# A change to a kernel

A Trainium2 kernel in raw Bass. Each change is traced through the code before it is run; then its result is given, and at the end why.

## The inputs

From the reference program:

~~~python
kernel_name = 'mk_hybrid_d2_jaxref_r8_d91d5f'
~~~

The reference program's inputs, by name, type and shape:

~~~text
L0_attn_a_x: float32 [32, 256, 128]
L0_attn_a_Wq: float32 [128, 128]
L0_attn_a_bq: float32 [128]
L0_attn_a_Wk: float32 [128, 128]
L0_attn_a_bk: float32 [128]
L0_attn_a_Wv: float32 [128, 128]
L0_attn_a_bv: float32 [128]
L0_attn_a_rel_emb: float32 [16, 511]
L0_attn_b_qkv_w: float32 [384, 128]
L0_attn_b_qkv_b: float32 [384]
L0_attn_b_out_w: float32 [128, 128]
L0_attn_b_out_b: float32 [128]
L0_ffn_Wg: float32 [8, 128]
L0_ffn_ln_scale: float32 [8, 128]
L0_ffn_ln_bias: float32 [8, 128]
L0_ffn_W1: float32 [8, 128, 32]
L0_ffn_b1: float32 [8, 32]
L0_ffn_W2: float32 [8, 32, 128]
L0_ffn_b2: float32 [8, 128]
L1_attn_a_Wq: float32 [128, 128]
L1_attn_a_bq: float32 [128]
L1_attn_a_Wk: float32 [128, 128]
L1_attn_a_bk: float32 [128]
L1_attn_a_Wv: float32 [128, 128]
L1_attn_a_bv: float32 [128]
L1_attn_a_Wo: float32 [128, 128]
L1_attn_a_bo: float32 [128]
L1_attn_a_rel_emb: float32 [257, 8]
L1_attn_b_w_qkv: float32 [3072, 128]
L1_attn_b_w_out: float32 [128, 1024]
L1_ffn_w_shared_in: float32 [128, 256]
L1_ffn_w_shared_out: float32 [128, 128]
L1_ffn_w1_shared: float32 [128, 256]
L1_ffn_w2: float32 [8, 128, 128]
L1_ffn_w_gate: float32 [128, 8]
L1_ffn_gate_bias: float32 [8]
~~~

## The kernel

This version passes the check below. Parts that the changes do not touch are left out, as marked.

~~~python
import numpy as np
import concourse.bass as bass
from concourse import mybir
from contextlib import ExitStack
F32 = mybir.dt.float32
BF16 = mybir.dt.bfloat16
ALU = mybir.AluOpType
ACT = mybir.ActivationFunctionType
AX = mybir.AxisListType
P = 128
D = 128
SEQ = 256
TPB = SEQ // P
NH = 16
DH = D // NH
PAD = 8
VW = 32
GH = P // VW
NG = NH // GH
# ... lines 20 to 24 left out
def chain(engine, sem, base):
    done = [0]
    def step(instruction):
        done[0] += 1
        instruction.then_inc(sem, 1)
    def settle(but=0):
        engine.wait_ge(sem, base + (done[0] - but))
    return step, settle, lambda: done[0]
def core(nc, ctx, n_batches):
    tiles = TPB * n_batches
    sb = lambda name, shape: ctx.enter_context(nc.sbuf_tensor(name, shape, F32))
    return {
        "nc": nc, "batches": n_batches, "tiles": tiles,
# ... lines 38 to 42 left out
        "ident": sb("ident", [P, P]),
        "psum": ctx.enter_context(nc.psum_tensor("banks", [P, 8, 512], F32)),
    }
def load_steps(c, ctx, x_dram, ident_dram):
# ... lines 47 to 49 left out
    sem = nc.alloc_semaphore
    x_loaded = [sem(f"x_loaded{k}") for k in range(n_chunks)]
    ident_loaded, zeroed, stats_done, moments_done = sem("ident_loaded"), sem("zeroed"), sem("l_stats"), sem("l_mom")
    stats = ctx.enter_context(nc.sbuf_tensor("l_stats_sb", [P, 8, 6], F32))
    def issue(sp):
# ... lines 55 to 57 left out
        sp.dma_start(c["ident"][:, :], ident_dram).then_inc(ident_loaded, 16)
# ... lines 59 to 121 left out
def store_stage(c, out_dram):
    nc = c["nc"]
    with nc.cleanup_on_exit(), ExitStack() as ctx:
        stored = nc.alloc_semaphore("stored")
# ... lines 126 to 134 left out
def later(n, by=1):
    return not isinstance(n, int) or n >= by
def each_pair(engine, count, unit):
    for u in range(2):
        unit(u, u)
    with engine.Fori(1, count // 2) as pair:
        for u in range(2):
            unit(pair * 2 + u, u)
def normalise(engine, c, xh, n, scale, tiles=TPB):
    for t in range(tiles):
        tile = bass.ds(n * tiles + t, 1)
        ins = engine.tensor_scalar(xh[:, t, :], c["x"][:, tile, :].rearrange("p a d -> p (a d)"),
                                      c["moments"][:, tile, 0], scale[:, tile], ALU.subtract, ALU.mult)
    return ins
def normalise_by_pool(pool, nc, c, xh, n, scale, centred, tiles=TPB):
    here = bass.ds(n * tiles, tiles)
    wide = lambda t: t.rearrange("p (t o) -> p t o", o=1).broadcast_to([P, tiles, D])
    nc.gpsimd.tensor_tensor(xh[:, :, :], c["x"][:, here, :], wide(c["moments"][:, here, 0]), ALU.subtract).then_inc(centred, 1)
    pool.wait_ge(centred, n + 1)
    return nc.gpsimd.tensor_tensor(xh[:, :, :], xh[:, :, :], wide(scale[:, here]), ALU.mult)
# ... lines 155 to 157 left out
    sb = lambda name, shape: ctx.enter_context(nc.sbuf_tensor(tag + name, shape, F32))
# ... lines 159 to 184 left out
def attention_bias_stage(c, w, x_dram, ident_dram):
    nc = c["nc"]
    scale = -1.0 / float(np.sqrt(DH))
    DEPTH = 4
    with nc.cleanup_on_exit(), ExitStack() as ctx:
        sb = lambda name, shape, dt=F32: ctx.enter_context(nc.sbuf_tensor("a_" + name, shape, dt))
        sem = lambda n: nc.alloc_semaphore("a_" + n)
        wq, wk, wv, bv = (sb(n, [P, D]) for n in ("wq", "wk", "wv", "bv"))
        bqk, zero = sb("bqk", [P, 2]), sb("zero", [P, 2])
        bias = sb("bias", [P, NH, TPB, SEQ])
        xh = sb("xh", [P, TPB, D])
        xt = sb("xt", [P, 2, SEQ])
        qk = sb("qk", [P, 2, SEQ])
        rest = sb("rest", [P, 2, SEQ])
        parts = sb("parts", [P, 3, 2, SEQ], BF16)
        stack = sb("stack", [P, 2, 2, NH, SEQ], BF16)
# ... lines 201 to 207 stand in the diff
        att = sb("att", [P, TPB, D])
        fresh, summed, added, add, measure, close = updater(c, ctx, "a_")
# ... lines 210 to 222 stand in the diff
        block = ctx.enter_context(nc.Block())
        @block.sync
        def _(sp):
            issue_loads(sp)
            for dst, src in ((wq, w["wq"]), (wk, w["wk"]), (wv, w["wv"]), (bv, w["bv"]), (bqk, w["bqk"])):
                sp.dma_start(dst[:, :], src).then_inc(weights, 16)
            for g in range(NG):
# ... lines 230 to 235 stand in the diff
            sp.wait_ge(cleared, 1)
            stack_up(0, 0)
            sp.wait_ge(preset, 4)
            stack_up(1, 1)
            each_pair(sp, c["batches"], lambda n, u: stack_up(n + 2, u))
            sp.wait_ge(stacked, STACK * (c["batches"] + 2))
        @block.gpsimd
        def _(pool):
# ... lines 244 to 248 left out
            def split(n):
                pool.wait_ge(qk_sb, n + 1)
                if later(n):
                    pool.wait_ge(stacked, STACK * n)
                step, settle, steps = chain(pool, pool_chain, n * 2)
                hi, mid, lo = (parts[:, k] for k in range(3))
                step(nc.gpsimd.tensor_tensor(hi, qk[:, :, :], zero[:, :].rearrange("p (a o) -> p a o", o=1).broadcast_to([P, 2, SEQ]), ALU.add))
                settle()
# ... lines 257 to 268 stand in the diff
            act.wait_ge(weights, 16 * 5)
            nc.scalar.mul(bqk[:, 0:1], bqk[:, 0:1], scale).then_inc(bq_ready, 1)
            def copy_xt(n, u):
                act.wait_ge(xt_ps, n + 1)
                if later(n, 2):
                    act.wait_ge(v_ps, n - 1)
                nc.scalar.activation(xt[:, u], ps_xt, ACT.Copy).then_inc(xt_sb, 1)
            def copy_qk(n):
                act.wait_ge(qk_ps, n + 1)
                if later(n):
                    act.wait_ge(parts_done, n)
# ... lines 280 to 300 stand in the diff
                    act.wait_ge(f_ps, n)
                nc.scalar.activation(ot[:, g, :], ps_o[:, g % 2, (g // 2) * SEQ:(g // 2 + 1) * SEQ],
# ... lines 303 to 330 stand in the diff
            take_moments(dve)
            take_rstd(dve)
            def norm(n):
                if later(n):
                    dve.wait_ge(xt_ps, n)
                normalise(nc.vector, c, xh, n, c["rstd"]).then_inc(xh_done, 1)
            def copy_v(n, u):
                dve.wait_ge(v_ps, n + 1)
                if later(n, 2):
                    dve.wait_ge(av_done, NG * (n - 1))
                nc.vector.tensor_tensor(va[:, u, :, :, 0:DH],
                                        ps_v.rearrange("p (t h d) -> p t h d", t=TPB, h=NH),
                                        bvb, ALU.add).then_inc(v_sb, 1)
            bvb = bv[:, :].rearrange("p (o h d) -> p o h d", o=1, h=NH).broadcast_to([P, TPB, NH, DH])
            def maxima(n, s):
# ... lines 346 to 365 stand in the diff
                step(nc.vector.reciprocal(rec[:, :], outs[:, :, DH]))
                settle()
                nc.vector.tensor_tensor(att[:, :, :].rearrange("p t (h d) -> p (t h) d", d=DH), outs[:, :, 0:DH],
                                                rec[:, :].rearrange("p (a o) -> p a o", o=1).broadcast_to([P, TPB * NH, DH]), ALU.mult).then_inc(f_done, 1)
            def finish(n, step, settle):
                dve.wait_ge(f_done, n + 1)
                close(dve, n, step, settle, att[:, :, :])
            def batch(n, u):
# ... lines 374 to 381 stand in the diff
                        divide(n - 1, step, settle)
                    if s == 5 and later(n):
                        dve.wait_ge(f_done, n)
                        add(n - 1, att[:, :, :])
                    if s in (6, 7, 8) and later(n):
                        dve.wait_ge(summed, n)
                        measure(dve, n - 1, step, settle, s - 6)
                    if s == 12:
                        copy_v(n + 1, 1 - u)
# ... lines 391 to 396 left out
            dve.wait_ge(bias_in, 16 * NG)
            for g in range(NG):
                group = bias[:, g * GH:(g + 1) * GH]
                nc.vector.tensor_scalar(group, group, -1.0, None, ALU.mult).then_inc(bias_neg, 1)
            dve.wait_ge(bias_neg, NG)
            maxima(0, 0)
            maxima(0, 1)
            each_pair(dve, c["batches"], batch)
            last = c["batches"] - 1
            step, settle, steps = chain(dve, dve_chain, last * 3)
# ... lines 407 to 409 left out
        def _(pe):
            def transpose_x(n):
# ... lines 412 to 415 left out
                if later(n, 3):
                    pe.wait_ge(f_done, n - 2)
                for t in range(TPB):
                    ins = nc.tensor.transpose(ps_xt[:, t * P:(t + 1) * P], xh[:, t, :], c["ident"][:, :])
# ... lines 420 to 426 left out
            def project_v(n, u):
# ... lines 428 to 430 left out
                if later(n, 2):
                    pe.wait_ge(f_done, n - 1)
# ... lines 433 to 435 left out
            def scores(n, u, s):
                h = n * NH + s
                if s == 0:
                    pe.wait_ge(stacked, STACK * (n + 1))
                if s >= 2 or later(n):
                    pe.wait_ge(m_done, h - 1)
                for qt in range(TPB):
                    ins = nc.tensor.matmul(ps_s[:, s % 2, qt * SEQ:(qt + 1) * SEQ], stack[:, u, 0, s, qt * P:(qt + 1) * P],
# ... lines 444 to 460 stand in the diff
                    pe.wait_ge(o_done, n * NG + g - 1)
                for kt in range(TPB):
                    for j in range(GH):
                        ins = nc.tensor.matmul(ps_o[j * VW:(j + 1) * VW, g % 2, (g // 2) * SEQ:(g // 2 + 1) * SEQ],
                                               va[:, u, kt, g * GH + j, :], pt[:, g % 2, j, kt, :],
                                               start=kt == 0, stop=kt == TPB - 1, tile_position=(0, j * VW))
                ins.then_inc(av_done, 1)
            def transpose_out(n):
                pe.wait_ge(o_done, NG * (n + 1))
# ... lines 470 to 472 left out
                for t in range(TPB):
                    for g in range(NG):
                        ins = nc.tensor.transpose(ps_f[:, t, g * P:(g + 1) * P], ot[:, g, t * P:(t + 1) * P], c["ident"][:, :])
                ins.then_inc(f_ps, 1)
            def batch(n, u):
                for s in range(NH):
                    scores(n, u, s + 3) if s + 3 < NH else scores(n + 1, 1 - u, s + 3 - NH)
                    transpose_p(n, s)
                    if s == 1 and later(n):
                        values(n - 1, 1 - u, NG - 1)
                    if s == 3 and later(n):
                        transpose_out(n - 1)
                    if s == 5:
                        transpose_x(n + 2)
                    if s == 7:
                        project_qk(n + 2, u)
                    if s == 11:
                        project_v(n + 1, 1 - u)
                    if s in (5, 9, 13):
                        values(n, u, (s - 5) // 4)
# ... lines 493 to 502 left out
            each_pair(pe, c["batches"], batch)
            last = c["batches"] - 1
            values(last, last % 2, NG - 1)
            transpose_out(last)
CH = 64
NC = NH * CH // P
NPIECE = 12
def causal_attention_stage(c, w):
    nc = c["nc"]
    scale = -1.0 / float(np.sqrt(CH))
    DEPTH = 4
    with nc.cleanup_on_exit(), ExitStack() as ctx:
        sb = lambda name, shape, dt=F32: ctx.enter_context(nc.sbuf_tensor("c_" + name, shape, dt))
        sem = lambda n: nc.alloc_semaphore("c_" + n)
# ... lines 517 to 523 left out
        sc, prob = sb("sc", [P, DEPTH, P + SEQ]), sb("prob", [P, DEPTH, P + SEQ])
        nmax, total, share = (sb(n, [P, DEPTH, TPB]) for n in ("nmax", "total", "share"))
        pt = sb("pt", [P, 4, P + SEQ])
        ot = sb("ot", [P, NC, SEQ])
        fresh, summed, added, add, measure, close = updater(c, ctx, "c_")
        ps_s, ps_t, ps_o, ring = c["psum"][:, 0:2], c["psum"][:, 2:4], c["psum"][:, 4:6], c["psum"][:, 6:8]
# ... lines 530 to 532 left out
        weights, preset, dve_chain = (sem(n) for n in ("weights", "preset", "dve_chain"))
        xh_done, xt_ps, xt_sb, piece_ps, act_pieces, dve_pieces = (
            sem(n) for n in ("xh_done", "xt_ps", "xt_sb", "piece_ps", "act_pieces", "dve_pieces"))
        passed, s_ready, m_done, e_done, inverted, n_done, t_done, ce_done, co_done, av_done, o_done, y_ps = (
            sem(n) for n in ("passed", "s_ready", "m_done", "e_done", "inverted", "n_done", "t_done", "ce_done", "co_done",
                             "av_done", "o_done", "y_ps"))
# ... lines 539 to 550 left out
        def copy_piece(copy, n, u, i):
            bank = piece_bank(i)
            if i < 8:
# ... lines 554 to 556 left out
                for j in range(2):
                    rows = slice(j * CH, (j + 1) * CH)
                    ins = nc.scalar.mul(q[rows, u, j, two, :].rearrange("p c t -> p (c t)"), bank[rows], scale)
# ... lines 560 to 563 left out
        def _(act):
            take_roots(act)
            def copy_xt(n):
# ... lines 567 to 569 left out
                nc.scalar.activation(xt[:, :], ps_xt, ACT.Copy).then_inc(xt_sb, 1)
            def piece(n, u, i):
                act.wait_ge(piece_ps, NPIECE * n + i + 1)
                if i == 0 and later(n, 2):
                    act.wait_ge(s_ready, NH * (n - 1))
                if i == 8 and later(n, 2):
                    act.wait_ge(av_done, NC * (n - 1))
                copy_piece(lambda out, in_: nc.scalar.activation(out, in_, ACT.Copy), n, u, i).then_inc(act_pieces, 1)
            def exps(n, s):
                h, at = n * NH + s, s % DEPTH
                act.wait_ge(m_done, h + 1)
                if s >= DEPTH or later(n):
                    act.wait_ge(t_done, h + 1 - DEPTH)
                for t, span in SPAN:
                    ins = nc.scalar.activation(prob[:, at, span], sc[:, at, span], ACT.Exp, bias=nmax[:, at, t:t + 1],
                                               scale=-1.0, accum_out=total[:, at, t:t + 1])
                ins.then_inc(e_done, 1)
            def copy_pt(n, s):
                act.wait_ge(t_done, n * NH + s + 1)
                ch = s // 2
                if ch >= 2 or later(n):
                    act.wait_ge(av_done, n * NC + ch - 1)
                nc.scalar.activation(pt[:, s % 4, :], ps_t[:, s % 2, 0:P + SEQ], ACT.Copy).then_inc(co_done, 1)
            def copy_out(n, ch):
                act.wait_ge(av_done, n * NC + ch + 1)
                if ch == 0 and later(n):
                    act.wait_ge(y_ps, n)
                nc.scalar.activation(ot[:, ch, :], ps_o[:, ch % 2, 0:SEQ], ACT.Copy).then_inc(o_done, 1)
# ... lines 598 to 601 left out
            exps(0, 0)
            def batch(n, u):
                for s in range(NH):
                    exps(n, s + 1) if s + 1 < NH else exps(n + 1, 0)
                    if s == 1:
                        copy_xt(n + 1)
                    if s >= 2 and s % 2 == 0 and s - 2 < NPIECE:
                        piece(n + 1, 1 - u, s - 2)
                    if s == 0 and later(n):
                        copy_pt(n - 1, NH - 1)
                        copy_out(n - 1, NC - 2)
                    if s == 2 and later(n):
                        copy_out(n - 1, NC - 1)
                    if s % 2 == 0 and s:
                        copy_pt(n, s - 1)
                    if s % 2 == 0 and s >= 4:
                        copy_out(n, s // 2 - 2)
            each_pair(act, c["batches"], batch)
            last = c["batches"] - 1
            copy_pt(last, NH - 1)
# ... lines 622 to 624 left out
        def _(dve):
# ... lines 626 to 630 left out
            def piece(n, u, i):
                dve.wait_ge(piece_ps, NPIECE * n + i + 1)
                if i == 1 and later(n, 2):
                    dve.wait_ge(s_ready, NH * (n - 1))
                if i == 9 and later(n, 2):
                    dve.wait_ge(av_done, NC * (n - 1))
                copy_piece(nc.vector.tensor_copy, n, u, i).then_inc(dve_pieces, 1)
            def maxima(n, s):
                h, at = n * NH + s, s % DEPTH
                dve.wait_ge(s_ready, h + 1)
                if s >= DEPTH or later(n):
                    dve.wait_ge(e_done, h + 1 - DEPTH)
                dve.sem_inc(passed, 1)
                for t, span in SPAN:
                    in1 = mask[:, P:SEQ] if t == 0 else mask[:, :]
                    ins = nc.vector.tensor_tensor_reduce(
                        out=sc[:, at, span], in0=ps_s[:, s % 2, span], in1=in1, scale=1.0, scalar=BIG, op0=ALU.add,
                        op1=ALU.min, accum_out=nmax[:, at, t:t + 1])
                ins.then_inc(m_done, 1)
            def invert(n, s):
                at = s % DEPTH
                dve.wait_ge(e_done, n * NH + s + 1)
                nc.vector.reciprocal(share[:, at, :], total[:, at, :]).then_inc(inverted, 1)
            def divide(n, s):
                at = s % DEPTH
                dve.wait_ge(inverted, n * NH + s + 1)
                for t, span in SPAN:
                    ins = nc.vector.tensor_scalar(prob[:, at, span], prob[:, at, span], share[:, at, t:t + 1], None, ALU.mult)
                ins.then_inc(n_done, 1)
            def copy_pt(n, s):
                dve.wait_ge(t_done, n * NH + s + 1)
                ch = s // 2
                if ch >= 2 or later(n):
                    dve.wait_ge(av_done, n * NC + ch - 1)
                nc.vector.tensor_copy(pt[:, s % 4, :], ps_t[:, s % 2, 0:P + SEQ]).then_inc(ce_done, 1)
# ... lines 666 to 674 left out
            def batch(n, u):
                step, settle, steps = chain(dve, dve_chain, (n - 1) * 2)
                for s in range(NH):
                    invert(n, s)
                    maxima(n, s + 2) if s + 2 < NH else maxima(n + 1, s + 2 - NH)
                    divide(n, s)
                    if s == 0:
                        norm(n + 1)
                    if s >= 3 and s % 2 and s - 2 < NPIECE:
                        piece(n + 1, 1 - u, s - 2)
                    if s % 2:
                        copy_pt(n, s - 1)
                    if s == 4 and later(n):
                        add_result(n - 1)
                    if s in (6, 8, 10) and later(n):
                        dve.wait_ge(summed, n)
                        measure(dve, n - 1, step, settle, s // 2 - 3)
            each_pair(dve, c["batches"], batch)
            last = c["batches"] - 1
            step, settle, steps = chain(dve, dve_chain, last * 2)
# ... lines 695 to 699 left out
        def _(pe):
            def transpose_x(n):
# ... lines 702 to 704 left out
                for t in range(TPB):
                    ins = nc.tensor.transpose(ps_xt[:, t * P:(t + 1) * P], xh[:, t, :], c["ident"][:, :])
                ins.then_inc(xt_ps, 1)
            def piece(n, i):
# ... lines 709 to 713 left out
                if i < 8:
                    for j in range(2):
                        at = (i // 2 * 2 + j) * P
                        ins = nc.tensor.matmul(bank[:, j * SEQ:(j + 1) * SEQ], (wk if i % 2 else wq)[:, at:at + P], xt[:, :],
# ... lines 718 to 722 left out
            def scores(n, u, s):
# ... lines 724 to 727 left out
                if s >= 2 or later(n):
                    pe.wait_ge(m_done, h - 1)
# ... lines 730 to 732 left out
                ins.then_inc(s_ready, 1)
            def transpose_p(n, s):
                pe.wait_ge(n_done, n * NH + s + 1)
                if s >= 2 or later(n):
                    pe.wait_ge(co_done if s % 2 else ce_done, n * (NH // 2) + s // 2)
                for i in range(3):
                    ins = nc.tensor.transpose(ps_t[:, s % 2, i * P:(i + 1) * P], prob[:, s % DEPTH, i * P:(i + 1) * P], c["ident"][:, :])
                ins.then_inc(t_done, 1)
            def values(n, u, ch):
                pe.wait_ge(ce_done, n * (NH // 2) + ch + 1)
                pe.wait_ge(co_done, n * (NH // 2) + ch + 1)
# ... lines 744 to 746 left out
                if ch >= 2 or later(n):
                    pe.wait_ge(o_done, n * NC + ch - 1)
                if ch == 1 and later(n):
                    pe.wait_ge(summed, n)
                for t in range(TPB):
                    for j in range(2):
                        head = 2 * ch + j
                        queries = slice(0, SEQ) if t == 0 else slice(P, SEQ)
                        weights_t = pt[:, head % 4, 0:SEQ] if t == 0 else pt[:, head % 4, SEQ:SEQ + P]
                        ins = nc.tensor.matmul(ps_o[j * CH:(j + 1) * CH, ch % 2, queries], v[:, u, t, head * CH:(head + 1) * CH],
                                               weights_t, start=t == 0, stop=t == TPB - 1, tile_position=(0, j * CH))
                ins.then_inc(av_done, 1)
            def project_out(n):
                pe.wait_ge(o_done, NC * (n + 1))
# ... lines 761 to 771 left out
            def batch(n, u):
                for s in range(NH):
                    scores(n, u, s + 3) if s + 3 < NH else scores(n + 1, 1 - u, s + 3 - NH)
                    transpose_p(n, s)
                    if s == 0:
                        transpose_x(n + 1)
                    if s == 1 and later(n):
                        values(n - 1, 1 - u, NC - 1)
                    if s >= 1 and s - 1 < NPIECE:
                        piece(n + 1, s - 1)
                    if s == 3 and later(n):
                        project_out(n - 1)
                    if s >= 3 and s % 2:
                        values(n, u, (s - 3) // 2)
# ... lines 786 to 789 left out
def gated_expert_stage(c, w, tag, out_dram=None):
# ... lines 791 to 794 left out
    with nc.cleanup_on_exit(), ExitStack() as ctx:
        sb = lambda name, shape, dt=F32: ctx.enter_context(nc.sbuf_tensor(tag + name, shape, dt))
        sem = lambda n: nc.alloc_semaphore(tag + n)
# ... lines 798 to 803 left out
        logit, prob, left, cand, pick1, pick2 = (sb(n, [P, BT, NE]) for n in ("logit", "prob", "left", "cand", "pick1", "pick2"))
# ... lines 805 to 809 left out
        weights, stored, rstd_done, centred, dve_chain, gate_chain = (
            sem(n) for n in ("weights", "stored", "rstd_done", "centred", "dve_chain", "gate_chain"))
        xh_done, xt_ps, xt_sb, logit_ps, logit_sb, exp_in, exp_out, ab_ps, gate_sb, hid_done, so_ps, r_ps, r_used, weighed = (
            sem(n) for n in ("xh_done", "xt_ps", "xt_sb", "logit_ps", "logit_sb", "exp_in", "exp_out", "ab_ps", "gate_sb",
# ... lines 814 to 837 left out
                    ins = nc.tensor.transpose(ps_xt[:, t * P:(t + 1) * P], xh[:, t, :], c["ident"][:, :])
# ... lines 839 to 897 left out
        def _(act):
            take_roots(act)
            def copy_xt(n, u):
# ... lines 901 to 903 left out
                nc.scalar.activation(xt[:, u], ps_xt, ACT.Copy).then_inc(xt_sb, 1)
# ... lines 905 to 909 left out
            def exp(n):
                act.wait_ge(exp_in, n + 1)
                nc.scalar.activation(prob[:, :, :], logit[:, :, :], ACT.Exp).then_inc(exp_out, 1)
# ... lines 913 to 921 left out
        def _(dve):
            take_rstd(dve)
            dve.sem_inc(rstd_done, 1)
# ... lines 925 to 930 left out
            def gate_front(n, g_step, g_settle):
# ... lines 932 to 936 left out
                nc.vector.tensor_tensor(logit[:, :, :], logit[:, :, :], wide(peak[:, :]), ALU.subtract).then_inc(exp_in, 1)
            def gate_back(n, u, i, g_step, g_settle):
# ... lines 939 to 955 left out
                else:
                    nc.vector.tensor_tensor(weight[:, u, :, :], prob[:, :, :], pick1[:, :, :], ALU.mult).then_inc(weighed, 1)
# ... lines 958 to 1002 left out
BT = 4
BTOK = BT * P
NE = 8
# ... lines 1006 to 1018 left out
def expert_stage(c, w, tag):
    nc = c["nc"]
    blocks = c["tiles"] // BT
    with nc.cleanup_on_exit(), ExitStack() as ctx:
        sb = lambda name, shape, dt=F32: ctx.enter_context(nc.sbuf_tensor(tag + name, shape, dt))
        sem = lambda n: nc.alloc_semaphore(tag + n)
# ... lines 1025 to 1041 left out
        weights, rstd_done, centred, fold_ps, ready, w_chain, dve_chain = (
            sem(n) for n in ("weights", "rstd_done", "centred", "fold_ps", "ready", "w_chain", "dve_chain"))
        xh_done, xt_ps, xt_sb, h_ps, logit_ps, h_sb, picked_done, pick_ps, pick_sb, mask_ps, masked_done, y_ps = (
            sem(n) for n in ("xh_done", "xt_ps", "xt_sb", "h_ps", "logit_ps", "h_sb", "picked_done", "pick_ps", "pick_sb",
# ... lines 1046 to 1067 left out
                    ins = nc.tensor.transpose(ps_xt[:, t * P:(t + 1) * P], xh[:, t, :], c["ident"][:, :])
# ... lines 1069 to 1086 left out
                    ins = nc.tensor.transpose(ps_pick[0:NE, t * P:(t + 1) * P], picked[:, t, :], c["ident"][:, :])
# ... lines 1088 to 1129 left out
        def _(act):
            take_roots(act)
            def copy_xt(n, u):
# ... lines 1133 to 1135 left out
                nc.scalar.activation(xt[:, u], ps_xt, ACT.Copy).then_inc(xt_sb, 1)
            def ahead(n, u):
# ... lines 1138 to 1148 left out
                nc.scalar.activation(pick32[:, u, :], ps_pick[0:NE, :], ACT.Copy).then_inc(pick_sb, 1)
# ... lines 1150 to 1154 left out
        def _(dve):
            take_rstd(dve)
            dve.sem_inc(rstd_done, 1)
# ... lines 1158 to 1189 left out
            def unit(n, u):
# ... lines 1191 to 1195 left out
                else:
                    dve.sem_inc(dve_chain, MEASURE_STEPS)
# ... lines 1198 to 1204 left out
def linear_attention_stage(c, w):
    nc = c["nc"]
    with nc.cleanup_on_exit(), ExitStack() as ctx:
        sb = lambda name, shape, dt=F32: ctx.enter_context(nc.sbuf_tensor("b_" + name, shape, dt))
        sem = lambda n: nc.alloc_semaphore("b_" + n)
# ... lines 1210 to 1228 left out
        weights, preset, cleared, rstd_done, centred, dve_chain, measure_chain, pool_chain, kept = (
            sem(n) for n in ("weights", "preset", "cleared", "rstd_done", "centred", "dve_chain", "measure_chain", "pool_chain", "kept"))
        xh_done, xt_ps, xt_sb, qk_ps, v_ps, raw_done, qk_sb, v_sb, kn_sum, kn_done, kv_ps, parts_done, stacked = (
            sem(n) for n in ("xh_done", "xt_ps", "xt_sb", "qk_ps", "v_ps", "raw_done", "qk_sb", "v_sb", "kn_sum", "kn_done",
                             "kv_ps", "parts_done", "stacked"))
        s_ready, m_done, av_done, o_done, f_ps, f_done, at_ps, at_sb, y_ps, y_used = (
            sem(n) for n in ("s_ready", "m_done", "av_done", "o_done", "f_ps", "f_done", "at_ps", "at_sb", "y_ps", "y_used"))
# ... lines 1236 to 1242 left out
        def _(sp):
# ... lines 1244 to 1256 left out
            sp.wait_ge(stacked, STACK * (c["batches"] + 2))
        @block.gpsimd
        def _(pool):
# ... lines 1260 to 1271 left out
            def split(n, u):
                pool.wait_ge(qk_sb, n + 1)
                step, settle, steps = chain(pool, pool_chain, n * 2)
                hi, mid, lo = (parts[:, u, k] for k in range(3))
                step(nc.gpsimd.tensor_tensor(hi, qk[:, :, :], zero[:, :].rearrange("p (a o) -> p a o", o=1).broadcast_to([P, 2, SEQ]), ALU.add))
                settle()
                nc.gpsimd.tensor_tensor(rest[:, :, :], qk[:, :, :], hi, ALU.subtract)
                step(nc.gpsimd.tensor_tensor(mid, qk[:, :, :], hi, ALU.subtract))
                settle()
                if later(n):
                    pool.wait_ge(stacked, STACK * n)
                if later(n, 2):
                    pool.wait_ge(s_ready, STEPS * (n - 1))
                nc.gpsimd.tensor_tensor(lo, rest[:, :, :], mid, ALU.subtract).then_inc(parts_done, 1)
            split(0, 0)
            split(1, 1)
            def batch(n, u):
                norm(n + 2)
                split(n + 2, u)
            each_pair(pool, c["batches"], batch)
        @block.scalar
        def _(act):
            take_roots(act)
            def copy_xt(n, u):
# ... lines 1296 to 1298 left out
                nc.scalar.activation(xt[:, u], ps_xt, ACT.Copy).then_inc(xt_sb, 1)
            def relu_qk(n):
# ... lines 1301 to 1304 left out
                nc.scalar.activation(raw[:, 1, :], ps_qk[:, SEQ:2 * SEQ], ACT.Relu, bias=bqk[:, 1:2]).then_inc(raw_done, 1)
            def keep(n, u):
                act.wait_ge(qk_sb, n + 1)
                if later(n, 2):
                    act.wait_ge(av_done, NG * (n - 1))
                nc.scalar.activation(late_q[:, u], qk[:, 0, P:SEQ], ACT.Copy).then_inc(kept, 1)
            def copy_out(n, g):
                act.wait_ge(av_done, n * NG + g + 1)
                if g == 0 and later(n):
                    act.wait_ge(f_ps, n)
                nc.scalar.activation(ot[:, g, :], ps_o[:, g % 2, (g // 2) * SEQ:(g // 2 + 1) * SEQ],
                                     ACT.Copy).then_inc(o_done, 1)
            def copy_att(n):
# ... lines 1318 to 1320 left out
                nc.scalar.activation(att_t[:, :], ps_at, ACT.Copy).then_inc(at_sb, 1)
            def batch(n, u):
                keep(n + 1, 1 - u)
                copy_xt(n + 2, u)
                copy_out(n, 0)
                relu_qk(n + 2)
                copy_out(n, 1)
                if later(n):
                    copy_att(n - 1)
                copy_out(n, 2)
                copy_out(n, 3)
# ... lines 1332 to 1340 left out
        def _(dve):
            take_rstd(dve)
            dve.sem_inc(rstd_done, 1)
# ... lines 1344 to 1351 left out
            def natural(n, u):
                dve.wait_ge(v_ps, n + 1)
                if later(n, 2):
                    dve.wait_ge(av_done, NG * (n - 1))
# ... lines 1356 to 1362 left out
            def state(n, u):
                dve.wait_ge(kv_ps, n + 1)
                nc.vector.tensor_tensor(kv[:, u, :], ps_kv, own[:, :], ALU.mult).then_inc(m_done, 1)
            def mask(n, s):
                dve.wait_ge(s_ready, n * STEPS + s + 1)
                if s >= 4:
                    dve.wait_ge(av_done, n * NG + s // 2 - 1)
                elif s % 2 == 0 and later(n):
                    dve.wait_ge(av_done, n * NG + s // 2 - 1)
                nc.vector.tensor_tensor(am[:, s % 4].rearrange("p h t q -> p (h t) q"),
                                        ps_slot[:, s % 3].rearrange("p (b q) -> p b q", q=P), every_block, ALU.mult).then_inc(m_done, 1)
            def divide(n, step, settle):
                outs = ps_f.rearrange("p t (h v) -> p (t h) v", v=VW)
                dve.wait_ge(f_ps, n + 1)
# ... lines 1377 to 1397 left out
            def batch(n, u):
                for s in range(SLOTS):
                    mask(n, s) if s < STEPS else state(n + 1, 1 - u)
                    if s == 1 and later(n):
                        divide(n - 1, *divide_chain(n - 1))
                    if s == 2 and later(n, 2):
                        measure_all(n - 2)
                    if s == 4:
                        natural(n + 1, 1 - u)
                    if s == 5:
                        features(n + 2)
                    if s == STEPS and later(n):
                        add_result(n - 1)
# ... lines 1411 to 1424 left out
        def _(pe):
# ... lines 1426 to 1433 left out
                    ins = nc.tensor.transpose(ps_xt[:, t * P:(t + 1) * P], xh[:, t, :], c["ident"][:, :])
# ... lines 1435 to 1461 left out
            def scores(n, u, s):
# ... lines 1463 to 1466 left out
                for j in range(2):
                    for t in range(TPB):
                        here = slice(t * P, (t + 1) * P)
                        at = (j * TPB + t) * P
# ... lines 1471 to 1497 left out
                        ins = nc.tensor.transpose(ps_f[:, t, g * P:(g + 1) * P], ot[:, g, t * P:(t + 1) * P], c["ident"][:, :])
# ... lines 1499 to 1503 left out
                    ins = nc.tensor.transpose(ps_at[:, t * P:(t + 1) * P], att[:, t, :], c["ident"][:, :])
# ... lines 1505 to 1511 left out
            def batch(n, u):
                for s in range(SLOTS):
                    if s == 5:
                        if later(n):
                            transpose_att(n - 1, n + 2)
                        state(n + 1, 1 - u)
                    else:
                        scores(n, u, s + 3) if s < 5 else scores(n + 1, 1 - u, s - 6)
                    if s == 0 and later(n):
                        transpose_out(n - 1)
                    if s == 2:
                        transpose_x(n + 2)
                    if s == 3:
                        project_v(n + 1, 1 - u)
                    if s == 4:
                        project_qk(n + 2, u)
                    if s in (2, 4, 6, 8):
                        values(n, u, s // 2 - 1)
                    if s == 6 and later(n):
                        project_out(n - 1, n + 3)
# ... lines 1532 to 1551 left out
def attention_relative_stage(c, w):
    nc = c["nc"]
    scale = -1.0 / float(np.sqrt(DH))
    with nc.cleanup_on_exit(), ExitStack() as ctx:
        sb = lambda name, shape, dt=F32: ctx.enter_context(nc.sbuf_tensor("r_" + name, shape, dt))
        sem = lambda n: nc.alloc_semaphore("r_" + n)
# ... lines 1558 to 1561 left out
        qt, kt = sb("qt", [P, SEQ]), sb("kt", [P, 2, SEQ])
# ... lines 1563 to 1567 left out
        nmax = sb("nmax", [P, 2, 2])
        prob = sb("prob", [P, 2, 2, SEQ])
        pt = sb("pt", [P, TPB, NH * TPB, P])
# ... lines 1571 to 1573 left out
        ps_s, ps_t, ps_o = c["psum"][:, 0:2], c["psum"][:, 2:4], c["psum"][:, 4:6]
        ps_qk, ps_xt, ps_v = c["psum"][:, 6], c["psum"][:, 7, 0:SEQ], c["psum"][:, 7, SEQ:2 * SEQ]
        ps_f, ps_at, ps_y = c["psum"][:, 6:8], c["psum"][:, 4, 0:SEQ], c["psum"][:, 4, SEQ:2 * SEQ]
        weights, preset, bq_ready, table_chain, table_done, pool_chain, dve_chain = (
# ... lines 1578 to 1580 left out
        s_ready, m_done, e_done, t_done, ce_done, co_done, av_done, o_done, f_ps, f_done, at_ps, at_sb, y_ps, y_used = (
            sem(n) for n in ("s_ready", "m_done", "e_done", "t_done", "ce_done", "co_done", "av_done", "o_done", "f_ps", "f_done",
                             "at_ps", "at_sb", "y_ps", "y_used"))
# ... lines 1584 to 1613 left out
        def _(pool):
# ... lines 1615 to 1620 left out
            def split(n, u):
                pool.wait_ge(qk_sb, n + 1)
                if later(n):
                    pool.wait_ge(stacked, STACK * n)
                if later(n, 2):
                    pool.wait_ge(s_ready, STEPS * (n - 1))
                step, settle, steps = chain(pool, pool_chain, n * 1)
                hi, mid, lo = (parts[:, k] for k in range(3))
                nc.gpsimd.tensor_tensor(rest[:, :, :], split_q[:, :, :], hi, ALU.subtract)
                step(nc.gpsimd.tensor_tensor(mid, split_q[:, :, :], hi, ALU.subtract))
                settle()
                nc.gpsimd.tensor_tensor(lo, rest[:, :, :], mid, ALU.subtract).then_inc(parts_done, 1)
                nc.gpsimd.tensor_tensor(spread[:, u], qt[:, :].rearrange("p (t q o) -> p q o t", t=TPB, o=1).broadcast_to([P, P, NH, TPB]),
                                        own[:, :].rearrange("p (o h t) -> p o h t", o=1, t=1).broadcast_to([P, P, NH, TPB]),
                                        ALU.mult).then_inc(spread_done, 1)
# ... lines 1636 to 1641 left out
        def _(act):
# ... lines 1643 to 1648 left out
            def copy_qk(n, u):
                act.wait_ge(qk_ps, n + 1)
                if later(n):
                    act.wait_ge(spread_done, n)
                    act.wait_ge(stacked, STACK * n)
                if later(n, 2):
                    act.wait_ge(s_ready, STEPS * (n - 1))
                nc.scalar.activation(kt[:, u, :], ps_qk[:, SEQ:2 * SEQ], ACT.Identity, bias=bqk[:, 1:2])
                nc.scalar.activation(qt[:, :], ps_qk[:, 0:SEQ], ACT.Identity, bias=bqk[:, 0:1], scale=scale)
            def copy_split_q(n):
                for dst in (split_q, parts[:, 0]):
                    for side in range(2):
                        own_tile = slice(side * P, (side + 1) * P)
                        ins = nc.scalar.activation(dst[:, side, own_tile], ps_qk[:, own_tile], ACT.Identity,
                                                   bias=bqk[:, 0:1], scale=scale)
                ins.then_inc(qk_sb, 1)
            def exps(n, s):
                h = n * STEPS + s
                act.wait_ge(m_done, h + 1)
                if s >= 2 or later(n):
                    act.wait_ge(t_done, h - 1)
                for i in range(2):
                    ins = nc.scalar.activation(prob[:, s % 2, i, :], ps_s[:, s % 2, i * SEQ:(i + 1) * SEQ], ACT.Exp,
                                               bias=nmax[:, s % 2, i:i + 1], scale=-1.0)
                ins.then_inc(e_done, 1)
            def copy_pt(n, s):
                act.wait_ge(t_done, n * STEPS + s + 1)
                if s == 1 and later(n):
                    act.wait_ge(av_done, n * NG)
                nc.scalar.activation(to_pt(s), from_ps(s), ACT.Copy).then_inc(co_done, 1)
# ... lines 1679 to 1692 left out
            def batch(n, u):
# ... lines 1694 to 1726 left out
        def _(dve):
# ... lines 1728 to 1746 left out
            def copy_pt(n, s):
                dve.wait_ge(t_done, n * STEPS + s + 1)
                if s == 0 and later(n):
                    dve.wait_ge(av_done, n * NG)
                nc.vector.tensor_copy(to_pt(s), from_ps(s)).then_inc(ce_done, 1)
# ... lines 1752 to 1765 left out
            def batch(n, u):
                step, settle, steps = chain(dve, dve_chain, (n - 1) * 3)
                for s in range(STEPS):
                    maxima(n, s + 1) if s + 1 < STEPS else maxima(n + 1, 0)
                    if s % 2:
                        copy_pt(n, s - 1)
                    if s == 3 and later(n):
                        divide(n - 1, step, settle)
                    if s == 5:
                        norm(n + 2)
                    if s == 7 and later(n):
                        add_result(n - 1)
                    if s in (8, 9, 10) and later(n):
                        dve.wait_ge(summed, n)
                        measure(dve, n - 1, step, settle, s - 8)
                    if s == 12:
                        copy_v(n + 1, 1 - u)
# ... lines 1783 to 1811 left out
        def _(pe):
# ... lines 1813 to 1820 left out
                    ins = nc.tensor.transpose(ps_xt[:, t * P:(t + 1) * P], xh[:, t, :], c["ident"][:, :])
# ... lines 1822 to 1839 left out
            def scores(n, u, s):
# ... lines 1841 to 1846 left out
                for i in range(2):
# ... lines 1848 to 1850 left out
                    for j in range(UQ):
                        both, at = pair_stack(u, q0 + j), P - 1 - (q0 + j)
# ... lines 1853 to 1887 left out
                        ins = nc.tensor.transpose(ps_f[:, t, g * P:(g + 1) * P], ot[:, g, t * P:(t + 1) * P], c["ident"][:, :])
# ... lines 1889 to 1892 left out
                    ins = nc.tensor.transpose(ps_at[:, t * P:(t + 1) * P], att[:, t, :], c["ident"][:, :])
# ... lines 1894 to 1899 left out
            def batch(n, u):
                for s in range(STEPS):
                    scores(n, u, s + 2) if s + 2 < STEPS else scores(n + 1, 1 - u, s + 2 - STEPS)
                    if s == 0 and later(n):
                        for g in range(NG):
                            values(n - 1, 1 - u, g)
                    transpose_p(n, s)
                    if s == 2 and later(n):
                        transpose_out(n - 1)
                    if s == 4 and later(n):
                        transpose_att(n - 1)
                    if s == 6 and later(n):
                        project_out(n - 1)
                    if s == 9:
                        transpose_x(n + 2)
                    if s == 11:
                        project_qk(n + 2, u)
                        project_v(n + 1, 1 - u)
# ... lines 1918 to 1933 left out
def lay_out(inputs):
# ... lines 1935 to 1965 left out
    for j in range(2):
        distance = np.clip(np.arange(REL_W) - (P - 1) - j * P, -REL_CLIP, REL_CLIP) + REL_CLIP
        for t in range(NTERM):
            at = j * P // 2 + t * DH
# ... lines 1970 to 2026 left out
~~~

## The check

Each version is built for the chip and then run in the instruction-level simulator with its race detector on. The run must end, and the outputs must be finite and agree with the reference within bounds. A version can fail by a data race, a semaphore race, a deadlock, NaN or inf, wrong values, a read of memory that it has not written, or a refusal by the build. The simulator fills memory that was never written with NaN and refuses most reads of bytes that still belong to an earlier tile. The race detector takes semaphore waits and drains, with what follows from them, as order. Queue order serves between TensorE's matmuls and transposes, except in the row-tile case below; on another engine it does not order a compute instruction's write after an earlier compute instruction's read, whatever the distance. It also counts as data races, when nothing orders them, two engines on one PSUM bank and 32-partition quadrant, reads included; two matmuls from different row tiles of one tiling mode into one bank and quadrant; and two Pool instructions in which different Q7 cores both read or both write the same 16 partitions, the cores being counted from each operand's start partition. A wait on an engine's compute instruction covers its earlier compute instructions. Most reads of SBUF or PSUM bytes last written under another tensor's name are refused, padding included.

## Change 1, to the kernel above

~~~diff
--- before.py
+++ after.py
@@ -201,7 +201,6 @@
         va = sb("va", [P, 2, TPB, NH, VW])
         sc = sb("sc", [P, DEPTH, TPB, SEQ])
         nmax = sb("nmax", [P, DEPTH, TPB])
-        prob = sb("prob", [P, DEPTH, TPB, SEQ])
         pt = sb("pt", [P, 2, GH, TPB, SEQ])
         ot = sb("ot", [P, NG, SEQ])
         rec = sb("rec", [P, TPB * NH])
@@ -210,13 +209,13 @@
         ps_s, ps_t, ps_o = c["psum"][:, 0:2], c["psum"][:, 2:4], c["psum"][:, 4:6]
         ps_qk, ps_xt, ps_v = c["psum"][:, 6], c["psum"][:, 7, 0:SEQ], c["psum"][:, 7, SEQ:2 * SEQ]
         ps_f = c["psum"][:, 6:8]
-        passed = sem("passed")
+        passed, passed_pool = sem("passed"), sem("passed_pool")
         weights, bias_in, preset, cleared, bias_neg, bq_ready = (
             sem(n) for n in ("weights", "bias_in", "preset", "cleared", "bias_neg", "bq_ready"))
         xh_done, xt_ps, xt_sb, qk_ps, v_ps, qk_sb, v_sb, parts_done, stacked, pool_chain = (
             sem(n) for n in ("xh_done", "xt_ps", "xt_sb", "qk_ps", "v_ps", "qk_sb", "v_sb", "parts_done", "stacked", "pool_chain"))
-        s_ready, m_done, e_done, t_done, ce_done, co_done, av_done, o_done, f_ps, f_done, dve_chain = (
-            sem(n) for n in ("s_ready", "m_done", "e_done", "t_done", "ce_done", "co_done", "av_done", "o_done", "f_ps", "f_done", "dve_chain"))
+        s_ready, m_done, less_done, t_done, e_done, av_done, o_done, f_ps, f_done, dve_chain = (
+            sem(n) for n in ("s_ready", "m_done", "less_done", "t_done", "e_done", "av_done", "o_done", "f_ps", "f_done", "dve_chain"))
         STACK = 16 * 2 * NTERM
         issue_loads, take_moments, ident_loaded = load_steps(c, ctx, x_dram, ident_dram)
         take_roots, take_rstd = rstd_steps(c, "a_", double=False)
@@ -230,6 +229,8 @@
                 sp.dma_start(bias[:, g * GH:(g + 1) * GH], w["bias"][:, g * GH:(g + 1) * GH]).then_inc(bias_in, 16)
             def stack_up(n, u):
                 sp.wait_ge(parts_done, n + 1)
+                if later(n, 2):
+                    sp.wait_ge(s_ready, NH * (n - 1))
                 for t in range(NTERM):
                     for side, part in ((0, Q_PART[t]), (1, K_PART[t])):
                         sp.dma_start(stack[t * DH:(t + 1) * DH, u, side], parts[:, part, side, :]).then_inc(stacked, 16)
@@ -257,12 +258,22 @@
                 nc.gpsimd.tensor_tensor(rest[:, :, :], qk[:, :, :], hi, ALU.subtract)
                 step(nc.gpsimd.tensor_tensor(mid, qk[:, :, :], hi, ALU.subtract))
                 settle()
-                if later(n, 2):
-                    pool.wait_ge(s_ready, NH * (n - 1))
                 nc.gpsimd.tensor_tensor(lo, rest[:, :, :], mid, ALU.subtract).then_inc(parts_done, 1)
+            def less_max(n, s):
+                at = s % DEPTH
+                pool.wait_ge(m_done, n * NH + s + 1)
+                pool.sem_inc(passed_pool, 1)
+                for qt in range(TPB):
+                    ins = nc.gpsimd.tensor_scalar(sc[:, at, qt, :], sc[:, at, qt, :], nmax[:, at, qt:qt + 1], None, ALU.subtract)
+                ins.then_inc(less_done, 1)
+            def batch(n, u):
+                for s in range(NH):
+                    less_max(n, s)
+                    if s == 10:
+                        split(n + 2)
             split(0)
             split(1)
-            each_pair(pool, c["batches"], lambda n, u: split(n + 2))
+            each_pair(pool, c["batches"], batch)
         @block.scalar
         def _(act):
             take_roots(act)
@@ -280,21 +291,12 @@
                 nc.scalar.activation(qk[:, 0, :], ps_qk[:, 0:SEQ], ACT.Identity, bias=bqk[:, 0:1], scale=scale)
                 nc.scalar.activation(qk[:, 1, :], ps_qk[:, SEQ:2 * SEQ], ACT.Identity, bias=bqk[:, 1:2]).then_inc(qk_sb, 1)
             def exps(n, s):
-                h, at = n * NH + s, s % DEPTH
-                act.wait_ge(m_done, h + 1)
-                if s >= DEPTH or later(n):
-                    act.wait_ge(t_done, h + 1 - DEPTH)
-                for qt in range(TPB):
-                    ins = nc.scalar.activation(prob[:, at, qt, :], sc[:, at, qt, :], ACT.Exp,
-                                               bias=nmax[:, at, qt:qt + 1], scale=-1.0)
-                ins.then_inc(e_done, 1)
-            def copy_pt(n, s):
-                act.wait_ge(t_done, n * NH + s + 1)
-                g, j = s // GH, s % GH
-                if j == 1 and (g > 1 or later(n)):
+                h, g = n * NH + s, s // GH
+                act.wait_ge(t_done, h + 1)
+                if s % GH == 0 and (g > 1 or later(n)):
                     act.wait_ge(av_done, n * NG + g - 1)
-                nc.scalar.activation(pt[:, g % 2, j], ps_t[:, s % 2].rearrange("p (k q) -> p k q", k=TPB),
-                                     ACT.Copy).then_inc(co_done, 1)
+                nc.scalar.activation(pt[:, g % 2, s % GH], ps_t[:, s % 2].rearrange("p (k q) -> p k q", k=TPB), ACT.Exp,
+                                     scale=-1.0).then_inc(e_done, 1)
             def copy_out(n, g):
                 act.wait_ge(av_done, n * NG + g + 1)
                 if g == 0 and later(n):
@@ -303,28 +305,21 @@
                                      ACT.Copy).then_inc(o_done, 1)
             def batch(n, u):
                 for s in range(NH):
-                    exps(n, s + 1) if s + 1 < NH else exps(n + 1, 0)
-                    if s == 0 and later(n):
-                        copy_pt(n - 1, NH - 1)
-                    if s == 0 and not later(n):
-                        copy_qk(1)
+                    exps(n, s)
                     if s == 2 and later(n):
                         copy_out(n - 1, NG - 1)
                     if s == 6:
                         copy_xt(n + 2, u)
                     if s == 9:
                         copy_qk(n + 2)
-                    if s % 2 == 0 and s:
-                        copy_pt(n, s - 1)
                     if s in (6, 10, 14):
                         copy_out(n, (s - 6) // 4)
             copy_xt(0, 0)
             act.wait_ge(bq_ready, 1)
             copy_qk(0)
             copy_xt(1, 1)
-            exps(0, 0)
+            copy_qk(1)
             each_pair(act, c["batches"], batch)
-            copy_pt(c["batches"] - 1, NH - 1)
             copy_out(c["batches"] - 1, NG - 1)
         @block.vector
         def _(dve):
@@ -346,20 +341,13 @@
                 h, at = n * NH + s, s % DEPTH
                 dve.wait_ge(s_ready, h + 1)
                 if s >= DEPTH or later(n):
-                    dve.wait_ge(e_done, h + 1 - DEPTH)
+                    dve.wait_ge(t_done, h + 1 - DEPTH)
                 dve.sem_inc(passed, 1)
                 for qt in range(TPB):
                     ins = nc.vector.tensor_tensor_reduce(
                         out=sc[:, at, qt, :], in0=ps_s[:, s % 2, qt * SEQ:(qt + 1) * SEQ], in1=bias[:, s, qt, :],
                         scale=1.0, scalar=BIG, op0=ALU.add, op1=ALU.min, accum_out=nmax[:, at, qt:qt + 1])
                 ins.then_inc(m_done, 1)
-            def copy_pt(n, s):
-                dve.wait_ge(t_done, n * NH + s + 1)
-                g, j = s // GH, s % GH
-                if j == 0 and (g > 1 or later(n)):
-                    dve.wait_ge(av_done, n * NG + g - 1)
-                nc.vector.tensor_copy(pt[:, g % 2, j], ps_t[:, s % 2].rearrange("p (k q) -> p k q", k=TPB)
-                                      ).then_inc(ce_done, 1)
             def divide(n, step, settle):
                 outs = ps_f.rearrange("p t (h v) -> p (t h) v", v=VW)
                 dve.wait_ge(f_ps, n + 1)
@@ -374,8 +362,6 @@
                 step, settle, steps = chain(dve, dve_chain, (n - 1) * 3)
                 for s in range(NH):
                     maxima(n, s + 2) if s + 2 < NH else maxima(n + 1, s + 2 - NH)
-                    if s % 2:
-                        copy_pt(n, s - 1)
                     if s == 2:
                         norm(n + 2)
                     if s == 4 and later(n):
@@ -444,17 +430,16 @@
                                            stack[:, u, 1, s, :], start=True, stop=True)
                 ins.then_inc(s_ready, 1)
             def transpose_p(n, s):
-                pe.wait_ge(e_done, n * NH + s + 1)
+                pe.wait_ge(less_done, n * NH + s + 1)
                 if s >= 2 or later(n):
-                    pe.wait_ge(co_done if s % 2 else ce_done, n * (NH // 2) + s // 2)
+                    pe.wait_ge(e_done, n * NH + s - 1)
                 for qt in range(TPB):
                     for kt in range(TPB):
                         ins = nc.tensor.transpose(ps_t[:, s % 2, kt * SEQ + qt * P:kt * SEQ + (qt + 1) * P],
-                                                  prob[:, s % DEPTH, qt, kt * P:(kt + 1) * P], c["ident"][:, :])
+                                                  sc[:, s % DEPTH, qt, kt * P:(kt + 1) * P], c["ident"][:, :])
                 ins.then_inc(t_done, 1)
             def values(n, u, g):
-                pe.wait_ge(ce_done, n * (NH // 2) + 2 * (g + 1))
-                pe.wait_ge(co_done, n * (NH // 2) + 2 * (g + 1))
+                pe.wait_ge(e_done, n * NH + (g + 1) * GH)
                 if g == 0:
                     pe.wait_ge(v_sb, n + 1)
                 if g >= 2:
~~~

### Trace

1. The hunks in order.
 - Buffers: `prob` goes; `sc` and `nmax` (DEPTH 4) stay.
 - Semaphores: `ce_done` and `co_done` go, `less_done` and `passed_pool` come; `e_done` now means "exponential written to `pt`".
 - SP `stack_up`: gains a wait on `s_ready` for n >= 2.
 - Pool: `split` loses that wait; a new `less_max` subtracts `nmax` from `sc` in place; a new `batch` runs 16 of them, with `split(n + 2)` after s = 10.
 - ACT: `exps` reads `ps_t` (banks 2, 3) and writes `pt`; `copy_pt` goes; `copy_qk(1)` moves ahead of the loop.
 - DVE: `maxima` waits on `t_done`; `copy_pt` goes.
 - PE: `transpose_p` reads `sc` and waits on `less_done` and `e_done`; `values` waits on `e_done`.

2. Arithmetic. The old form gave exp(-sc + nmax), then a transpose. The new form gives `sc - nmax`, a transpose, then `ACT.Exp` with `scale=-1.0`, so exp(nmax - sc). A transpose commutes with an elementwise function, and the per-row minimum is taken off while the row still lies on its partition. The output index `pt[:, g % 2, s % GH]` equals the old `j = s % GH`. The value is the same.

3. Legality of `less_max`. The operands `sc[:, at, qt, :]` and `nmax[:, at, qt:qt + 1]` are SBUF, F32, on 128 partitions from 0. The Trainium skill's GPSIMD page bars PSUM to this engine; neither operand is in PSUM. Both instructions start at partition 0, so each Q7 core keeps to its own 16 partitions and no cross-core read or write arises. ACT reads `ps_t` from PSUM and writes SBUF, as `copy_pt` did.

4. Does any slot of `sc` get overwritten while in use? `maxima` for head h writes slot h % 4 after `dve.wait_ge(t_done, h + 1 - DEPTH)`. For h = 4 that is `t_done` >= 1: transpose 0 has completed. That transpose waited `less_done` >= 1, raised on the second subtraction of head 0, and a wait covers earlier instructions of the engine. So the Pool reads of `sc` and `nmax`, the Pool writes and the PE reads all precede the new write. For n = 1, s = 0, h = 16: `t_done` >= 13, head 12, slot 0. The return path, `pool.wait_ge(m_done, n * NH + s + 1)`, orders DVE's fresh write before the subtraction. Closed in both directions.

5. PSUM banks 2 and 3. `transpose_p(n, s)` waits `e_done` >= n*16 + s - 1. For s = 2, n = 0 that is 1, so exps(0,0) has left bank 2. For n = 1, s = 0: 15, head 14, even bank. For s = 1: 16, head 15. ACT reads bank s % 2 only after `t_done` >= h + 1. No engine pair meets in a bank, and DVE has left these banks altogether.

6. `pt` reuse. The wait sits at `s % GH == 0`. For n = 0, g = 2 it is `av_done` >= 1, so values(0,0), the former reader of half 0, is done. For n = 1, g = 0: 3, values(0,2), half 0. For g = 1: 4, values(0,3), half 1. Heads 1 to 3 of a group come later on ACT, behind that same wait. `values(n, u, g)` waits `e_done` >= n*16 + 4(g+1), the fourth head of the group. Closed.

7. The moved `s_ready` wait. It protected `stack[u]`, which `scores` reads and the DMAs of `stack_up` write. For `stack_up(2, 0)` SP now waits `s_ready` >= 16, all of batch 0, before the DMA itself. On Pool, the write of `parts` is guarded by `pool.wait_ge(stacked, STACK * n)` at the top of `split`, which also orders the reuse of `rest` behind the previous `lo`, since stacked follows `parts_done`. Could increments of two stack_ups mix in `stacked`? stack_up(n+1) needs `parts_done` n+2, from split(n+1), which waited stacked >= STACK*(n+1). They stay apart. `passed_pool` is only incremented and never waited on.

8. Waits lost with `copy_pt`. PE used to wait on DVE's `ce_done`, which also ordered PE after older DVE reads of banks 6 and 7 (`copy_v`, `divide`). `scores` waits `m_done` h-1 on every step: at s = 3, scores(n,6) waits for maxima(n,4), which DVE issued after `copy_v(n)` of the previous batch, so `transpose_out(n-1)` follows it. For `divide`, `transpose_x` carries `f_done`. DVE's own reuse of `rec` and `att` comes after `f_ps`, raised by PE after such a wait, and `measure` has `summed`. On ACT, PE's waits on `e_done` and `o_done` replace `co_done`. DVE's removed wait on `av_done` guarded `pt` only; `copy_v` keeps its own.

9. Deadlock at the start. Pool runs split(0) and split(1) before less_max(0,0). split(1) needs `qk_sb` 2, from ACT's `copy_qk(1)`, now ahead of every exps. That needs `qk_ps` 2 and `parts_done` 1; split(0) supplies the latter. The PE prologue (lines 493 to 502) is left out, but the loop projects only n + 2, so project_qk(1) precedes the loop. If initial scores stand before it, they need `stacked` and `m_done`, and maxima(0,0) and (0,1) need no ACT or Pool product from the loop. No cycle is visible. maxima(0,4) needs transpose 0, which needs less 0, which is then free to run.

10. Deadlock in a middle trip. After less_max(n,10) Pool halts in split(n+2) until `qk_sb` n+3, raised by ACT after exps(n,9). That needs t_done for head 9, hence less 9, already done on Pool. copy_qk(n+2) needs project_qk(n+2) at PE s = 7, before transpose 9, and `parts_done` n+2 from the previous batch. Pool's `stacked` wait needs stack_up(n+1), which needs scores of batch n-1, all issued. ACT's copy_out(n,0) at s = 6 needs values(n,0) at PE s = 5, which needs exps up to 3. exps(n,4) needs values(n-1,3), at PE s = 1 with `e_done` n*16. copy_out(n-1,3) after exps(n,2) feeds transpose_out at PE s = 3, then DVE divide at s = 4. Each need points backwards.

11. The last trip. exps(last,15) raises `e_done` to 16 per batch times the batches, which the closing `values(last, ..., NG - 1)` needs. SP's stack_up(last+2) needs `s_ready` 16*(last+1), given by scores(last,15). The extra maxima(last+1,0) and (1) wait on transposes of heads 12 and 13 of the last batch, which are issued. Old `exps(last+1, 0)` no longer exists, and nothing waits for it.

12. Weighing. The riskiest new access is Pool's in-place subtraction on `sc` between DVE's write and PE's read; `pool.wait_ge(m_done, ...)`, `pe.wait_ge(less_done, ...)` and DVE's `t_done` wait close it on three sides. No fault follows from the printed lines; what remains is the unseen prologue and Pool's acceptance of `tensor_scalar` with a pointer scalar. The forecast is a pass.

Verdict before the run: it passes the check (chance of passing: 85 in 100).

### Result

The version passed the check. It also gave the right result on a Trainium2 chip.

## Why change 1 passed

A near version deadlocked:

~~~text
DeadlockException: Deadlock detected!
simulate(): machine quiescent with 30 timeline(s) still parked — deadlock:
  core 0 I-1161: parked on SemWait { wait: SyncWait { sync_type: semaphore, id: 120, ant_name: Some("a_s_ready"), wait_mode: sem_ge_imm, wait_value: Some(5), wait_reg: None }, receive_overhead_ns: 11 }
  core 0 I-179: parked on SemWait { wait: SyncWait { sync_type: semaphore, id: 115, ant_name: Some("a_qk_sb"), wait_mode: sem_ge_imm, wait_value: Some(2), wait_reg: None }, receive_overhead_ns: 8 }
[cut]
~~~

From that version to this one:

~~~diff
--- before.py
+++ after.py
@@ -210,5 +210,5 @@
         ps_qk, ps_xt, ps_v = c["psum"][:, 6], c["psum"][:, 7, 0:SEQ], c["psum"][:, 7, SEQ:2 * SEQ]
         ps_f = c["psum"][:, 6:8]
-        passed = sem("passed")
+        passed, passed_pool = sem("passed"), sem("passed_pool")
         weights, bias_in, preset, cleared, bias_neg, bq_ready = (
             sem(n) for n in ("weights", "bias_in", "preset", "cleared", "bias_neg", "bq_ready"))
@@ -230,4 +230,6 @@
             def stack_up(n, u):
                 sp.wait_ge(parts_done, n + 1)
+                if later(n, 2):
+                    sp.wait_ge(s_ready, NH * (n - 1))
                 for t in range(NTERM):
                     for side, part in ((0, Q_PART[t]), (1, K_PART[t])):
@@ -257,10 +259,9 @@
                 step(nc.gpsimd.tensor_tensor(mid, qk[:, :, :], hi, ALU.subtract))
                 settle()
-                if later(n, 2):
-                    pool.wait_ge(s_ready, NH * (n - 1))
                 nc.gpsimd.tensor_tensor(lo, rest[:, :, :], mid, ALU.subtract).then_inc(parts_done, 1)
             def less_max(n, s):
                 at = s % DEPTH
                 pool.wait_ge(m_done, n * NH + s + 1)
+                pool.sem_inc(passed_pool, 1)
                 for qt in range(TPB):
                     ins = nc.gpsimd.tensor_scalar(sc[:, at, qt, :], sc[:, at, qt, :], nmax[:, at, qt:qt + 1], None, ALU.subtract)
@@ -306,6 +307,4 @@
                 for s in range(NH):
                     exps(n, s)
-                    if s == 0 and not later(n):
-                        copy_qk(1)
                     if s == 2 and later(n):
                         copy_out(n - 1, NG - 1)
@@ -320,4 +319,5 @@
             copy_qk(0)
             copy_xt(1, 1)
+            copy_qk(1)
             each_pair(act, c["batches"], batch)
             copy_out(c["batches"] - 1, NG - 1)
~~~

The start-up order on ACT and Pool could most easily have broken, and the code decides it. Pool runs `split(0)` and `split(1)` before `less_max(0, 0)`, and `split(1)` waits for `qk_sb` 2. `exps(0, 0)` now waits for `t_done` 1, so for PE's first transpose, which waits for `less_done` 1 from Pool. `copy_qk(1)` must therefore precede every `exps`; the line ahead of `each_pair` does that.

The near version issued `copy_qk(1)` after `exps(n, s)` at s = 0, closing the cycle: Pool on ACT, ACT on PE, PE on Pool. Its message fits: I-179 is parked on `a_qk_sb` at 2, the wait of `split(1)`. I-1161, on `a_s_ready` at 5, is likely `maxima(0, 4)`: `scores(0, 4)` stands behind the stuck first transpose. In the starting kernel `exps(0, 0)` waited on `m_done` 1, which needs `split(0)` from Pool but not `split(1)`.

A later cycle also lay in the near version (not run, since it stopped earlier). `split(2)`, after `less_max(0, 10)`, waited for `s_ready` 16. `scores(0, 15)` stands behind `transpose_p(0, 11)`, which needs `less_max(0, 11)`, behind that split. Putting the wait in `stack_up` on SP frees Pool. What `passed_pool` prevents is not shown.

The trace in hindsight. The forecast was right. Step 9 decided it: `split(1)` needs `qk_sb` 2, and `copy_qk(1)` stands ahead of every `exps`. Step 7 checked the moved `s_ready` wait for data safety only; that the move also removes a Pool cycle was not stated, though step 10 followed the new waits of that middle trip and found no cycle. Step 9 rested on the left-out PE prologue, and step 12 left Pool's `tensor_scalar` with a per-partition operand open. The simulator pass settles both for the check, and the chip run gave the right result.

To carry over. When a change routes one engine's per-step work through another engine, list what the second engine runs before its first step and check that none of it needs an instruction queued behind the first engine's new wait. Repeat this for each mid-loop call, such as a `split` that waits on scores still to come.
